# A change to a kernel

A Trainium2 kernel in raw Bass. Each change is traced through the code before it is run; then its result is given, and at the end why.

## The inputs

The reference program's inputs, by name, type and shape:

~~~text
L0_attn_x: float32 [8, 512, 512]
L0_attn_Wq: float32 [512, 1024]
L0_attn_Wk: float32 [512, 256]
L0_attn_Wv: float32 [512, 256]
L0_attn_Wo: float32 [1024, 512]
L0_attn_lambda_q1: float32 [32]
L0_attn_lambda_k1: float32 [32]
L0_attn_lambda_q2: float32 [32]
L0_attn_lambda_k2: float32 [32]
L0_attn_gn_w: float32 [1024]
L0_attn_gn_b: float32 [1024]
L0_ffn_gate_w: float32 [8, 512]
L0_ffn_w_gate: float32 [8, 512, 352]
L0_ffn_w_up: float32 [8, 512, 352]
L0_ffn_w_down: float32 [8, 352, 512]
~~~

## The kernel

This version passes the check below. Parts that the changes do not touch are left out, as marked.

~~~python
from contextlib import ExitStack
import math
import numpy as np
import concourse.bass as bass
from concourse import mybir
F32 = mybir.dt.float32
F32R = mybir.dt.float32r
BF16 = mybir.dt.bfloat16
I32 = mybir.dt.int32
U32 = mybir.dt.uint32
ALU = mybir.AluOpType
ACT = mybir.ActivationFunctionType
AX = mybir.AxisListType.X
P = 128
B, T, D = 8, 512, 512
H, KV, DH = 16, 4, 32
HD = 2 * DH
RK = H // KV
NT = T // P
DC = D // P
FC = H * HD // P
E, TOPK, I = 8, 2, 352
N = B * T
# ... lines 24 to 29 left out
LAMBDA_INIT = 0.8 - 0.6 * math.exp(-0.3 * 0)
NEG = -3.0e38
UNITS = [(0, (0, 1)), (0, (2, 3)), (1, (0, 1)), (1, (2, 3))] + [(i, (h,)) for i in (2, 3) for h in range(RK)]
NU = len(UNITS)
UB = NU * KV
assert UB % 6 == 0
LAG_T, LAG_V = 3, 4
SEQ = [("q", 2), ("q", 3), ("k", 1), ("q", 4), ("q", 5), ("q", 6), ("q", 7), ("k", 0), ("q", 0), ("q", 1), ("v", 0), ("v", 1)]
PER = len(SEQ)
NGRP = PER - 2
HEAD = [("k", 0), ("q", 0), ("q", 1), ("v", 0), ("v", 1)]
# ... lines 41 to 47 stand in the diff
OP0 = 20
for _i in range(NT):
    for _q in range(4):
        TAIL_PE[OP0 + 4 * _i + _q] = [("oproj", _i, _q)]
for _i in range(NT):
    TAIL_PE[OP0 + 19 + _i] = [("xT", _i)]
TAIL_PE[OP0 + 23] = [("logits", 0, 0)]
TAIL_PE[OP0 + 24] = [("logits", 0, 1)]
TAIL_PE[OP0 + 26] = [("rank", 0)]
TAIL_ORDER = [("ctxT", c) for c in range(FC)] + [("gn", 0)] + [("oproj", i) for i in range(NT)] \
    + [("xT", i) for i in range(NT)] + [("logits", 0), ("rank", 0)]
TAIL_N = len(TAIL_ORDER)
def layer_kernel(nc, x, xT_d, wT_d, wv_d, wo_d, lam_d, gnw_d, gnb_d, gate_d, wg_d, wu_d, wd_d,
                 rope_d, ident_d, identb_d, maskb_d, tri_d, avg_d, small_d, plan_d, out):
    x1_dram = nc.dram_tensor("x1_rows", [N, D], F32, kind="Internal").ap()
# ... lines 63 to 68 stand in the diff
            return keep.enter_context(nc.sbuf_tensor(name, shape, dt))
        ident = sbk("ident", [P, P])
        ones = sbk("ones", [P, P])
        slots = sbk("slots", [P, N // P, TOPK], U32)
        wts = sbk("wts", [P, N // P, TOPK])
        msum = sbk("msum", [P, E])
        exp_tab = sbk("exp_tab", [1, MT], I32)
# ... lines 76 to 82 stand in the diff
        with ExitStack() as weights:
            wgu = weights.enter_context(nc.sbuf_tensor("wgu", [P, E * DC * 2 * I], F32))
            wd = weights.enter_context(nc.sbuf_tensor("wd", [P, E * len(IC) * D], F32))
            ew_in = [weights.enter_context(nc.semaphore(f"expert_w_in{e}")) for e in range(E)]
            wgu_v = wgu[:].rearrange("p (e c g i) -> p e c g i", e=E, c=DC, g=2)
            wd_v = wd[:].rearrange("p (e c d) -> p e c d", e=E, c=len(IC))
            def load_weights(sp, e):
                for g, w in enumerate((wg_d, wu_d)):
                    sp.dma_start(wgu_v[:, e, :, g, :], w[e].rearrange("(c p) i -> p c i", p=P)).then_inc(ew_in[e], 16)
                sp.dma_start(wd_v[:, e, 0:2, :], wd_d[e, 0:2 * P].rearrange("(c p) d -> p c d", p=P)).then_inc(ew_in[e], 16)
                sp.dma_start(wd_v[0:I - 2 * P, e, 2, :], wd_d[e, 2 * P:I]).then_inc(ew_in[e], 16)
            plan_block(nc, plan_d, load_weights, xs_dram, ones, msum, slots, out_slots,
                       exp_tab, row_tab)
# ... lines 96 to 102 stand in the diff
            return ctx.enter_context(nc.sbuf_tensor(name, shape, dt))
        def pb(name, shape, dt=F32):
            return ctx.enter_context(nc.psum_tensor(name, shape, dt))
        def sem(name):
            return ctx.enter_context(nc.semaphore(name))
        wqk = [sb(f"wqk{r}", [P, DC, 2, P], F32R) for r in range(2)]
        wv = sb("wv", [P, DC, 2, KV * HD], F32R)
        wo = sb("wo", [P, FC, D])
        gate = sb("gate", [P, DC, E])
        rope_t = sb("rope_t", [P, 4, T])
        identb = sb("identb", [P, P], BF16)
        maskb = sb("maskb", [P, P], BF16)
        tri = sb("tri", [P, P])
        avg = sb("avg", [P, P])
        gnw = sb("gnw", [P, FC])
        gnb = sb("gnb", [P, FC])
        small = sb("small", [P, 2, NT, E])
        lam_in = sb("lam_in", [P, 4, DH])
        lam_pr = sb("lam_pr", [P, 2, DH])
        lam_s = sb("lam_s", [P, 2])
        lam_e = sb("lam_e", [P, 2])
        neg_lam = sb("neg_lam", [P, 1])
        eps_t = sb("eps_t", [P, 1])
# ... lines 126 to 136 stand in the diff
        sums = [sb(f"sums{r}", [P, NT, 2, RK]) for r in range(2)]
        rsum = [sb(f"rsum{r}", [P, NT, 2, RK]) for r in range(2)]
        rho = [sb(f"rho{r}", [P, NT, RK]) for r in range(2)]
        expd = [sb(f"expd{r}", [P, 1024]) for r in range(3)]
        mixed = [sb(f"mixed{r}", [P, 512]) for r in range(3)]
        probsT = [sb(f"probsT{r}", [P, 512]) for r in range(2)]
        ctxn = sb("ctxn", [P, NT, H * HD])
        ctxT = sb("ctxT", [P, FC, T])
        bn = sb("bn", [P, FC, 6])
        st = sb("st", [P, FC, 2])
        st2 = sb("st2", [P, FC, 2])
# ... lines 148 to 175 left out
        prep = pb("prep", [P, 512])
# ... lines 177 to 179 left out
        lam_exp = sem("lam_exp")
        lam_ready = sem("lam_ready")
        xT_in = sem("xT_in")
        xint_in = sem("xint_in")
        xh_ready = sem("xh_ready")
        xl_ready = sem("xl_ready")
        wraw_in = [sem(f"wraw_in{r}") for r in range(4)]
        wh_ready = sem("wh_ready")
        wl_ready = sem("wl_ready")
        wsplit_early = sem("wsplit_early")
        wsplit_stored = sem("wsplit_stored")
# ... lines 191 to 201 stand in the diff
        exp_done = sem("exp_done")
        rsum_step = sem("rsum_step")
        rho_step = sem("rho_step")
        mix_ready = sem("mix_ready")
        pT_full = sem("pT_full")
        pT_out = sem("pT_out")
        ctx_full = sem("ctx_full")
        ctx_scaled = sem("ctx_scaled")
        tail_full = sem("tail_full")
        tail_act = sem("tail_act")
        tail_dve = sem("tail_dve")
# ... lines 213 to 229 left out
        waited = sem("waited")
        def apart(e):
            e.sem_inc(waited, 1)
        def at_least(e, s, v):
            if not isinstance(v, int) or v > 0:
                e.wait_ge(s, v)
        raw_flat = [w[:].rearrange("p a b -> p (a b)") for w in (ctxT, ctxn)]
        GW = DC * P
        def raw_group(i):
            w = raw_flat[i // 8][:, (i % 8) * GW:(i % 8 + 1) * GW]
            return w.rearrange("p (c f) -> p c f", c=DC)
# ... lines 241 to 247 stand in the diff
        RAW = [g for g in WORDER if g != "v"]
        def fill_no(b, idx):
            return LEAD + PER * b + idx + 1
        def group_no(b, idx):
            return LEAD - 2 + NGRP * b + idx
# ... lines 253 to 259 stand in the diff
        DVE_TAIL = [("gn", 0)] + [("oproj", i) for i in range(NT)] + [("logits", 0), ("rank", 0)]
        def tail_bank_free(e, b, *task):
            n = TAIL_ORDER.index(task)
            if n == 0:
                return
            before = TAIL_ORDER[n - 1]
            if before in ACT_TAIL:
                e.wait_ge(tail_act, b * len(ACT_TAIL) + ACT_TAIL.index(before) + 1)
            else:
                e.wait_ge(tail_dve, b * len(DVE_TAIL) + DVE_TAIL.index(before) + 1)
        def batches(eng, body, end):
# ... lines 271 to 275 left out
        def steps(b, first, last):
# ... lines 277 to 282 left out
        def fills(s, last, lag):
            for start, idx in STARTS.items():
                if start == s - lag and not (last and idx >= THIS_BATCH):
                    yield idx
        @block.sync
        def _(sp):
            sp.dma_start(x1[:], xT_d[:, 0]).then_inc(xT_in, 16)
            for i in range(3):
                sp.dma_start(raw_group(i), wT_d[:, i]).then_inc(wraw_in[min(i, 1)], 16)
            for dst, src in ((rope_t[:], rope_d), (lam_in[:], lam_d.unsqueeze(0).broadcast_to([P, 4, DH])),
                             (ident[:], ident_d), (identb[:], identb_d), (maskb[:], maskb_d)):
                sp.dma_start(dst, src).then_inc(consts_in, 16)
            sp.dma_start(raw_v, wv_d).then_inc(wraw_in[2], 16)
            for i in range(3, NGRP):
                sp.dma_start(raw_group(i), wT_d[:, i]).then_inc(wraw_in[3], 16)
# ... lines 298 to 330 stand in the diff
                sp.dma_start(wsplit_dram[:, SEQ.index(g)], HOME[g].bitcast(F32)).then_inc(wsplit_stored, 16)
            for b in range(1, B):
                sp.dma_start(xint_dram[:, b], xT_d[:, b]).then_inc(xint_in, 16)
            sp.wait_ge(wsplit_early, 16 * 2)
            sp.wait_ge(wsplit_stored, 16 * 8)
            def load_x(b):
                at_least(sp, x1_stored, 16 * b)
                apart(sp)
                at_least(sp, scattered, 16 * NT * TOPK * b)
                apart(sp)
                sp.dma_start(x1[:], x[b].rearrange("(i p) d -> p i d", p=P)).then_inc(x_in, 16)
            def store_x1(b):
                sp.wait_ge(x1_ready, NT * (b + 1))
                apart(sp)
                sp.dma_start(x1_dram[bass.ds(b * T, T), :].rearrange("(i p) d -> p i d", p=P), x1[:]) \
                  .then_inc(x1_stored, 16)
            def body(b, first, last):
                for idx, (kind, j) in enumerate(SEQ[:NGRP]):
                    if last and idx >= THIS_BATCH:
                        continue
                    sp.wait_ge(prep_full, fill_no(b, idx))
                    apart(sp)
                    if not (last and idx + 2 >= THIS_BATCH):
                        sp.dma_start(wqk[idx % 2][:].bitcast(F32), wsplit_dram[:, (idx + 2) % NGRP]).then_inc(w_in[idx % 2], 16)
                    if idx == 6 and not last:
                        if first:
                            sp.wait_ge(xint_in, 16 * (B - 1))
# ... lines 358 to 364 stand in the diff
                if not first:
                    store_x1(b - 1)
            def end(b):
                load_x(b - 1)
                store_x1(b - 1)
                sp.wait_ge(x1_stored, 16 * b)
            batches(nc.sync, body, end)
        @block.gpsimd
        def _(pool):
            def take_vals(n, kv):
                if not (isinstance(n, int) and n < KV):
# ... lines 376 to 383 stand in the diff
                nc.gpsimd.tensor_tensor(parts[r2][:, 1, :], turned[:], parts[r2][:, 0, :].bitcast(F32),
                                        ALU.subtract).then_inc(lo_done, 1)
            idx = sb("idx", [P, NT, TOPK], U32)
            idx_copied = sem("idx_copied")
            def take_slots(b):
                pool.wait_ge(slots_ready, b + 1)
                apart(pool)
                nc.gpsimd.tensor_copy(idx[:], slots[:, bass.ds(b * NT, NT), :]).then_inc(idx_copied, 1)
                pool.wait_ge(idx_copied, b + 1)
                pool.wait_ge(x1_ready, NT * (b + 1))
                apart(pool)
            def scatter(i, k):
                nc.gpsimd.indirect_dma_start(
                    xs_dram, bass.IndirectOffsetOnAxis(ap=idx[:, i, k:k + 1], axis=0), x1[:, i, :], None,
# ... lines 398 to 406 stand in the diff
                    if not first and not second:
                        if s == 0:
                            take_slots(b - 2)
                        if s < NT * TOPK:
                            scatter(s // TOPK, s % TOPK)
                    if s == LAG_V + 1 and not first:
                        take_vals(b * KV + KV - 1, KV - 1)
                    if s >= UB - 2 and not last:
                        pool.wait_ge(prep_out, fill_no(b, PER - 1))
                        for k in range(KV - 1):
                            if s == UB - 2 + k // 2:
                                take_vals((b + 1) * KV + k, k)
            def end(b):
                for n in (b - 2, b - 1):
                    take_slots(n)
                    for i in range(NT):
                        for k in range(TOPK):
                            scatter(i, k)
# ... lines 425 to 431 stand in the diff
                take_vals(kv, kv)
            body(0, True, False, False)
            body(1, False, True, False)
            with nc.gpsimd.Fori(2, B - 1) as b:
                body(b, False, False, False)
            body(B - 1, False, False, True)
            end(B)
        @block.tensor
        def _(pe):
            def fill_part(kind, j, part, w, count):
                if part == 0:
                    at_least(pe, prep_out, count - 1)
                if kind == "v":
                    here = slice((2 * j + part) * P, (2 * j + part + 1) * P)
                    o = prep[:, part * KV * HD:(part + 1) * KV * HD]
                    for c in range(DC):
                        nc.tensor.matmul(o, xh[:, c, here], wv[:, c, 0, :], start=(c == 0), stop=False)
                        nc.tensor.matmul(o, xh[:, c, here], wv[:, c, 1, :], start=False, stop=False)
                        mm = nc.tensor.matmul(o, xl[:, c, here], wv[:, c, 0, :], start=False, stop=(c == DC - 1))
                else:
                    for c in range(2 * part, 2 * part + 2):
                        nc.tensor.matmul(prep[:], w[:, c, 0, :], xh[:, c, :], start=(c == 0), stop=False)
                        nc.tensor.matmul(prep[:], w[:, c, 0, :], xl[:, c, :], start=False, stop=False)
                        mm = nc.tensor.matmul(prep[:], w[:, c, 1, :], xh[:, c, :], start=False, stop=(c == DC - 1))
                if part == 1:
                    mm.then_inc(prep_full, 1)
            def scores(b, s, u, kv):
                i, heads = UNITS[s % NU]
                if s % NU == 0:
                    idx = (-1, 1, 4, 6)[kv]
                    for k in (idx, idx - 1):
                        pe.wait_ge(stacked[half(b, k)], stack_total(b, k))
                at_least(pe, exp_done, u - 1)
                slot, w = (256, 256) if i < 2 else (512, P * (i + 1))
                for a, h in enumerate(heads):
                    for c in range(2):
                        o = (2 * a + c) * slot
                        nc.tensor.matmul(S[s % 2][:, o:o + w], qT[kv % 2][:, 2 * h + c, i * P:(i + 1) * P],
                                         kT[kv][:, c, 0:w], start=True, stop=False)
                        mm = nc.tensor.matmul(S[s % 2][:, o + i * P:o + (i + 1) * P], identb[:], maskb[:],
                                              start=False, stop=True)
                mm.then_inc(scores_ready, 1)
            def transposes(sl, u):
                i, heads = UNITS[sl % NU]
                pe.wait_ge(mix_ready, u + 1)
                at_least(pe, pT_out, u)
# ... lines 478 to 483 left out
            def values(sl, u):
# ... lines 485 to 487 left out
                if sl % NU == 0:
                    pe.wait_ge(vals_ready, batch_reg[0] * KV + kv + 1)
                if heads[0] == 0:
                    at_least(pe, ctx_scaled, tiles_before(sl, u))
# ... lines 492 to 497 left out
            def tiles_before(sl, u):
                local = (sl // NU) * NT + UNITS[sl % NU][0]
                if isinstance(u, int):
                    return (u // UB) * KV * NT + local
                return batch_of(u, sl) * (KV * NT) + local
# ... lines 503 to 505 left out
            def tail_task(b, task):
                kind = task[0]
                if kind == "ctxT":
                    c = task[1]
                    if c % (FC // KV) == 0:
                        pe.wait_ge(ctx_scaled, (b * KV + c // (FC // KV) + 1) * NT)
# ... lines 512 to 515 left out
                elif kind == "gn":
# ... lines 517 to 520 left out
                elif kind == "oproj":
# ... lines 522 to 530 left out
                elif kind == "xT":
# ... lines 532 to 534 left out
                    for c in range(DC):
                        mm = nc.tensor.transpose(tail[:, c * P:(c + 1) * P], x1[:, i, c * P:(c + 1) * P], ident[:])
                    mm.then_inc(tail_full, 1)
                elif kind == "logits":
                    if task[2] == 0:
                        tail_bank_free(pe, b, "logits", 0)
                    for i in range(2 * task[2], 2 * task[2] + 2):
                        for c in range(DC):
                            mm = nc.tensor.matmul(tail[:, i * E:(i + 1) * E], ctxT[:, i, c * P:(c + 1) * P],
                                                  gate[:, c, :], start=(c == 0), stop=(c == DC - 1))
# ... lines 545 to 556 left out
            def body(b, first, last):
                batch_reg[0] = b
                for s, kv, u in steps(b, first, last):
# ... lines 560 to 562 left out
                    for idx in fills(s, last, 1):
                        fill_part(*SEQ[idx], 1, wqk[idx % 2][:], fill_no(b, idx))
# ... lines 565 to 567 left out
                    for idx in fills(s, last, 0):
                        if idx == 7:
                            pe.wait_ge(xl_ready, b + 2)
                        if SEQ[idx][0] != "v" and not (first and idx < 2):
                            pe.wait_ge(w_in[idx % 2], 16 * (b * (NGRP // 2) + idx // 2))
                        fill_part(*SEQ[idx], 0, wqk[idx % 2][:], fill_no(b, idx))
# ... lines 574 to 585 left out
            for i, (kind, j) in enumerate(HEAD):
                pe.wait_ge(wl_ready, min(i, LEAD - 2) + 1)
                for part in range(2):
                    fill_part(kind, j, part, HOME.get((kind, j)), i + 1)
# ... lines 590 to 594 left out
        def _(act):
            def take_v(j, count, before):
                act.wait_ge(prep_full, count)
                at_least(act, vals_ready, before)
                nc.scalar.activation(vnext[:, 2 * j:2 * j + 2, :].rearrange("p t f -> p (t f)"), prep[:], ACT.Copy) \
                  .then_inc(prep_out, 1)
            def exps(s, u):
# ... lines 602 to 604 left out
                at_least(act, mix_ready, u - 2)
# ... lines 606 to 613 left out
            def take_probsT(sl, u):
# ... lines 615 to 617 left out
                at_least(act, ctx_full, u - 1)
                nc.scalar.activation(probsT[sl % 2][:, 0:w], PTp[:, 0:w], ACT.Copy).then_inc(pT_out, 1)
            def tail_task(b, task):
                kind = task[0]
                if kind == "ctxT":
# ... lines 623 to 625 left out
                elif kind == "xT":
                    act.wait_ge(tail_full, tail_count(b, *task))
                    nc.scalar.activation(ctxT[:, task[1], :], tail[:], ACT.Copy).then_inc(tail_act, 1)
                elif kind == "gn":
                    act.wait_ge(gvar_ready, b + 1)
                    nc.scalar.activation(gsd[:], gvar[:], ACT.Sqrt, bias=eps_t[:, 0:1]).then_inc(gsd_ready, 1)
                elif kind == "ln":
                    act.wait_ge(mv_ready, b + 1)
                    nc.scalar.activation(xsd[:], mv[:, :, 1], ACT.Sqrt, bias=eps_t[:, 0:1]).then_inc(xsd_ready, 1)
                elif kind == "wt":
# ... lines 636 to 645 left out
            def body(b, first, last):
                for s, kv, u in steps(b, first, last):
# ... lines 648 to 650 left out
                    if s == X_ROUND and not last:
                        round_x(b + 1, xl[:].bitcast(F32))
                    for idx in fills(s, last, 1):
                        if SEQ[idx][0] == "v":
                            take_v(SEQ[idx][1], fill_no(b, idx), (b + 1) * KV)
# ... lines 656 to 670 left out
                if g in (("q", 6), ("q", 7)):
                    act.wait_ge(wsplit_early, 16 * 2)
                    act.wait_ge(prep_full, 2)
                nc.scalar.activation(HOME[g][:, :, 0, :], raw_group(RAW.index(g)), ACT.Copy).then_inc(wh_ready, 1)
            for j in range(2):
                take_v(j, LEAD - 1 + j, 0)
            act.wait_ge(lam_step, 3)
            nc.scalar.activation(lam_e[:], lam_s[:], ACT.Exp).then_inc(lam_exp, 1)
            batches(nc.scalar, body, end)
        @block.vector
        def _(dve):
# ... lines 682 to 690 stand in the diff
                dve.wait_ge(rope_done, n + 1)
                nc.vector.tensor_copy(parts[r2][:, 0, :], turned[:]).then_inc(hi_done, 1)
            def maxes(s, u):
                i, heads = UNITS[s % NU]
                dve.wait_ge(scores_ready, u + 1)
                slot, w, k = (256 if i < 2 else 512), P * (i + 1), 2 * len(heads)
                v = S[s % 2][:, 0:k * slot].rearrange("p (k w) -> p k w", w=slot)[:, :, 0:w]
                nc.vector.tensor_reduce(neg_max[s % 3][:, 0:k], v, AX, ALU.max, negate=True).then_inc(max_ready, 1)
            def inverse_sums(sl, u):
                i, heads = UNITS[sl % NU]
                kv = sl // NU
# ... lines 702 to 705 left out
            def ratios(sl, u):
# ... lines 707 to 711 left out
                nc.vector.scalar_tensor_tensor(out=rr[:, i, h0:h0 + nh], in0=L[:, i, 0, h0:h0 + nh],
                                               scalar=neg_lam[:, 0:1], in1=Q[:, i, 1, h0:h0 + nh],
                                               op0=ALU.mult, op1=ALU.mult).then_inc(rho_step, 1)
            def mix(sl, u):
# ... lines 716 to 719 left out
                at_least(dve, pT_full, u - 2)
                for a, h in enumerate(heads):
                    e1 = expd[sl % 3][:, 2 * a * slot:2 * a * slot + w]
                    e2 = expd[sl % 3][:, (2 * a + 1) * slot:(2 * a + 1) * slot + w]
                    ins = nc.vector.scalar_tensor_tensor(out=mixed[sl % 3][:, a * 256:a * 256 + w], in0=e2,
                                                         scalar=rr[:, i, h:h + 1], in1=e1, op0=ALU.mult, op1=ALU.add)
                ins.then_inc(mix_ready, 1)
            def scale_out(b, sl, u):
# ... lines 728 to 732 left out
                if i == 0 and not (isinstance(b, int) and b == 0):
                    dve.wait_ge(tail_full, tail_count(b - 1, "ctxT", (kv + 1) * (FC // KV) - 1))
                nc.vector.tensor_tensor(ctxn[:, i, kv * RK * HD:(kv + 1) * RK * HD].rearrange("p (h d) -> p h d", h=RK),
                                        O[:], rsum[kv % 2][:, i, 0, :].unsqueeze(2).broadcast_to([P, RK, HD]),
                                        ALU.mult).then_inc(ctx_scaled, 1)
# ... lines 738 to 743 left out
            def tail_work(b, what, j):
                if what == "bn":
                    dve.wait_ge(tail_act, b * len(ACT_TAIL) + j + 1)
                    ins = nc.vector.bn_stats(out=bn[:, j, :], in_=ctxT[:, j, :])
                    if j == FC - 1:
                        link(b, ins)
                        apart(dve)
                elif what == "gstats":
# ... lines 752 to 755 left out
                    link(b, nc.vector.tensor_tensor(st2[:, :, 1], st[:, :, 0], st[:, :, 0], ALU.mult))
                    nc.vector.tensor_tensor(st2[:, :, 1], st2[:, :, 1], st[:, :, 1], ALU.add).then_inc(st_ready, 1)
                elif what == "gvar":
# ... lines 759 to 762 left out
                    link(b, nc.vector.tensor_tensor(gvar[:], gst[:, :, 0], gst[:, :, 0], ALU.mult))
                    nc.vector.tensor_tensor(gvar[:], gst[:, :, 1], gvar[:], ALU.subtract).then_inc(gvar_ready, 1)
                elif what == "gaffine":
                    dve.wait_ge(gsd_ready, b + 1)
                    link(b, nc.vector.reciprocal(grs[:], gsd[:]))
                    link(b, nc.vector.scalar_tensor_tensor(out=gsc[:], in0=grs[:], scalar=1.0 - LAMBDA_INIT, in1=gnw[:],
                                                           op0=ALU.mult, op1=ALU.mult))
                    link(b, nc.vector.tensor_tensor(gms[:], gst[:, :, 0], gsc[:], ALU.mult))
                    link(b, nc.vector.scalar_tensor_tensor(out=gbi[:], in0=gnb[:], scalar=1.0 - LAMBDA_INIT, in1=gms[:],
                                                           op0=ALU.mult, op1=ALU.subtract))
                elif what == "norm":
                    ins = nc.vector.tensor_scalar(ctxT[:, j, :], ctxT[:, j, :], gsc[:, j:j + 1], gbi[:, j:j + 1],
                                                  ALU.mult, ALU.add)
                    if j == FC - 1:
                        ins.then_inc(norm_ready, 1)
                elif what == "resid":
# ... lines 779 to 784 left out
                    apart(dve)
# ... lines 786 to 788 left out
                elif what == "ln":
# ... lines 790 to 792 left out
                    nc.vector.tensor_scalar(x1[:, j, :], x1[:, j, :], mv[:, j, 0:1], xrs[:, j:j + 1],
                                            ALU.subtract, ALU.mult).then_inc(x1_ready, 1)
                elif what == "route":
# ... lines 796 to 798 left out
                    apart(dve)
# ... lines 800 to 802 left out
                    apart(dve)
# ... lines 804 to 813 left out
                elif what == "slots":
# ... lines 815 to 818 left out
                    for k in range(TOPK):
                        nc.vector.tensor_tensor(pr[:, k], rank[:], pick[:, k], ALU.mult)
                    link(b, nc.vector.tensor_reduce(msum_t[:], member[:].rearrange("p i e -> p e i"), AX, ALU.add))
                    nc.vector.tensor_tensor(msum[:], msum[:], msum_t[:], ALU.add)
                    here = bass.ds(b * NT, NT)
                    link(b, nc.vector.tensor_reduce(slotf[:].rearrange("p k i -> p (k i)"),
                                                    pr[:].rearrange("p k i e -> p (k i) e"), AX, ALU.add))
                    nc.vector.tensor_copy(slots[:, here, :], slotf[:].rearrange("p k i -> p i k")).then_inc(slots_ready, 1)
                    dve.wait_ge(ed_ready, b + 1)
                    link(b, nc.vector.tensor_scalar(ed1[:], ed[:], 1.0, None, ALU.add))
                    link(b, nc.vector.reciprocal(wts[:, here, 0], ed1[:]))
                    nc.vector.tensor_tensor(wts[:, here, 1], ed[:], wts[:, here, 0], ALU.mult)
# ... lines 831 to 836 left out
            for i in range(NT):
                mine.setdefault(OP0 + 4 * i + 3, []).append(("resid", i))
            for i in range(NT):
                mine.setdefault(OP0 + 17 + i // 2, []).append(("ln", i))
            mine[OP0 + 24] = [("route", 0)]
            mine[OP0 + 26] = [("slots", 0)]
            def body(b, first, last):
                links[0] = 0
                for s, kv, u in steps(b, first, last):
                    if lagged(b, s, LAG_V + 1, first):
                        scale_out(b if s > LAG_V else b - 1, *lagged(b, s, LAG_V + 1, first))
# ... lines 848 to 854 stand in the diff
                        mix(*lagged(b, s, 2, first))
                    if lagged(b, s, 1, first):
                        ratios(*lagged(b, s, 1, first))
                    for idx in fills(s, last, 1):
                        if SEQ[idx][0] != "v":
                            rotate(group_no(b, idx), fill_no(b, idx), SEQ[idx][0])
                    if s == X_LOW and not last:
                        low_x(b + 1, xl[:].bitcast(F32))
                    if not first:
                        for what, j in mine.get(s, []):
# ... lines 865 to 885 left out
                g = WORDER[i]
                dve.wait_ge(wh_ready, i + 1)
                if g == "v":
                    raw, home = raw_v, wv[:]
                else:
                    raw, home = raw_group(RAW.index(g)), HOME[g]
                nc.vector.tensor_tensor(home[:, :, 1, :], raw, home[:, :, 0, :].bitcast(F32), ALU.subtract).then_inc(wl_ready, 1)
            for i in range(3):
                low_w(i)
            dve.wait_ge(consts_in, 16 * NCONST)
# ... lines 896 to 902 stand in the diff
            nc.vector.tensor_tensor(lam_pr[:], lv[:, :, 0], lv[:, :, 1], ALU.mult).then_inc(lam_step, 1)
            dve.wait_ge(lam_step, 2)
            nc.vector.tensor_reduce(lam_s[:], lam_pr[:], AX, ALU.add).then_inc(lam_step, 1)
            dve.wait_ge(lam_exp, 1)
            nc.vector.scalar_tensor_tensor(out=neg_lam[:], in0=lam_e[:, 1:2], scalar=-LAMBDA_INIT, in1=lam_e[:, 0:1],
                                           op0=ALU.add, op1=ALU.subtract).then_inc(lam_ready, 1)
            dve.wait_ge(lam_ready, 1)
            batches(nc.vector, body, end)
def plan_block(nc, plan_d, load_weights, xs_dram, ones, msum, slots, out_slots, exp_tab, row_tab):
    with ExitStack() as ctx:
        def sb(name, shape, dt=F32):
            return ctx.enter_context(nc.sbuf_tensor(name, shape, dt))
        def sem(name):
            return ctx.enter_context(nc.semaphore(name))
# ... lines 917 to 955 left out
        def _(pool):
            pool.wait_ge(pad_ready, 1)
            for e in range(E):
                nc.gpsimd.indirect_dma_start(xs_dram, bass.IndirectOffsetOnAxis(ap=padi[:, e:e + 1], axis=0),
# ... lines 960 to 962 left out
        def _(dve):
# ... lines 964 to 979 left out
            link(nc.vector.tensor_scalar(gap[:], nt[:], float(P), -float(R), ALU.mult, ALU.add))
            for e in range(1, E):
                ins = nc.vector.tensor_scalar(hop[:, e - 1, :], sf[:], float(e * R), gap[:, e - 1:e], ALU.is_ge, ALU.mult)
# ... lines 983 to 986 left out
            link(nc.vector.tensor_tensor(cp[:], incl, nt[0:1, :].unsqueeze(1).broadcast_to([1, E, E]), ALU.mult))
            link(nc.vector.tensor_reduce(ci[:], cp[:], AX, ALU.add))
            link(nc.vector.tensor_tensor(ge[:], kio, ci[:].unsqueeze(1).broadcast_to([1, MT, E]), ALU.is_ge))
            link(nc.vector.tensor_tensor(gn[:], ge[:], nt[0:1, :].unsqueeze(1).broadcast_to([1, MT, E]), ALU.mult))
            nc.vector.tensor_reduce(ek[:], ge[:], AX, ALU.add)
            link(nc.vector.tensor_reduce(sk[:], gn[:], AX, ALU.add))
            link(nc.vector.tensor_scalar(live[:], ge[:, :, E - 1], -1.0, 1.0, ALU.mult, ALU.add))
            link(nc.vector.tensor_tensor(jk[:], kio[:, :, 0], sk[:], ALU.subtract))
            link(nc.vector.tensor_tensor(jk[:], jk[:], live[:], ALU.mult))
            link(nc.vector.tensor_tensor(ek[:], ek[:], live[:], ALU.mult))
            link(nc.vector.tensor_scalar(rk[:], ek[:], float(R), None, ALU.mult))
            link(nc.vector.scalar_tensor_tensor(out=rk[:], in0=jk[:], scalar=float(P), in1=rk[:],
                                                op0=ALU.mult, op1=ALU.add))
            nc.vector.tensor_copy(exp_tab[:], ek[:])
            link(nc.vector.tensor_copy(row_tab[:], rk[:]))
def expert_block(nc, wgu, wd, ew_in, load_weights, xs_dram, ys_dram, x1_dram, x_early, x_early_in, ident, exp_tab, row_tab):
    with ExitStack() as ctx:
        def sb(name, shape, dt=F32):
            return ctx.enter_context(nc.sbuf_tensor(name, shape, dt))
        def pb(name, shape):
            return ctx.enter_context(nc.psum_tensor(name, shape, F32))
        def sem(name):
            return ctx.enter_context(nc.semaphore(name))
# ... lines 1010 to 1036 left out
        def _(sp):
            def load(k, r, wait):
# ... lines 1039 to 1041 left out
                sp.dma_start(xin[r][:], xs_dram[bass.ds(row, P), :]).then_inc(rows_in[r], 16)
# ... lines 1043 to 1049 left out
            with nc.sync.Fori(E - 1, E - 1 + EARLY) as m:
# ... lines 1051 to 1053 left out
                sp.dma_start(x_early[:, bass.ds(t, 1), :].rearrange("p a d -> p (a d)"),
                             x1_dram[bass.ds(t * P, P), :]).then_inc(x_early_in, 16)
# ... lines 1056 to 1096 left out
        def _(pe):
            def expert(k):
                return nc.tensor.value_load(exp_tab[0:1, bass.ds(k, 1)], min_val=0, max_val=E - 1)
            def x_transpose(k, r):
                pe.wait_ge(rows_in[r], fills(k, r))
                if not (isinstance(k, int) and k == 0):
                    pe.wait_ge(xT_out, k)
                for c in range(DC):
                    mm = nc.tensor.transpose(xTp[:, c * P:(c + 1) * P], xin[r][:, c * P:(c + 1) * P], ident[:])
                mm.then_inc(xT_full, 1)
            def fills(k, r):
                return 16 * (k // 2 + 1) if isinstance(k, int) else (k - r) * 8 + 16
            def gate_up(k, r, half, e):
                if half == 0:
# ... lines 1111 to 1114 left out
                ps = (G, U)[half][r]
                for c in range(DC):
                    mm = nc.tensor.matmul(ps[:, 0:I], xinT[r][:, c * P:(c + 1) * P],
                                          wgu[:, bass.ds(e * (DC * GU) + (c * GU + half * I), I)],
                                          start=(c == 0), stop=(c == DC - 1))
                mm.then_inc((g_full, gu_full)[half], 1)
# ... lines 1121 to 1136 left out
            def step(k, r, last=False):
                if not last:
# ... lines 1139 to 1141 left out
                if not last:
# ... lines 1143 to 1158 left out
            step(MT - 1, 1, last=True)
        @block.vector
        def _(dve):
            def hidden(k, r):
# ... lines 1163 to 1166 left out
                nc.vector.tensor_tensor(hid[r][:], U[r][:, 0:I], sg[r][:], ALU.mult).then_inc(hid_ready, 1)
# ... lines 1168 to 1194 left out
def combine_block(nc, x1_dram, ys_dram, slots, wts, x_early, x_early_in, out):
    NTT = N // P
    with ExitStack() as ctx:
        def sb(name, shape, dt=F32):
            return ctx.enter_context(nc.sbuf_tensor(name, shape, dt))
        def sem(name):
            return ctx.enter_context(nc.semaphore(name))
# ... lines 1202 to 1205 left out
        idx = [sb(f"cidx{r}", [P, TOPK], U32) for r in range(G)]
# ... lines 1207 to 1226 left out
        def apart(e):
            e.sem_inc(waited, 1)
# ... lines 1229 to 1232 left out
        def _(sp):
            with nc.sync.Fori(1, rounds) as m:
                for r in range(G):
                    t = m * G + r
                    sp.wait_ge(idx_ready, t + 1)
                    sp.dma_start(x_late[:, bass.ds(t - G, 1), :].rearrange("p a d -> p (a d)"),
                                 x1_dram[bass.ds(t * P, P), :]).then_inc(x_in[r], 16)
        @block.gpsimd
        def _(pool):
            def gather(t, r, wait):
                if wait:
                    pool.wait_ge(summed, t - G + 1)
                    apart(pool)
# ... lines 1246 to 1248 left out
                apart(pool)
# ... lines 1250 to 1283 left out
        def _(dve):
# ... lines 1285 to 1287 left out
            def add_first(m, r):
# ... lines 1289 to 1296 left out
                nc.vector.scalar_tensor_tensor(out=res[r][:], in0=ya[r][:, 0, :], scalar=weights(t)[:, 0:1], in1=xr,
                                               op0=ALU.mult, op1=ALU.add).then_inc(first_added, 1)
            def add_second(t, r):
                dve.wait_ge(first_added, t + 1)
                nc.vector.scalar_tensor_tensor(out=res[r][:], in0=ya[r][:, 1, :], scalar=weights(t)[:, 1:2],
                                               in1=res[r][:], op0=ALU.mult, op1=ALU.add).then_inc(summed, 1)
# ... lines 1303 to 1305 left out
            def moments(t, r):
                dve.wait_ge(bn_done, t + 1)
                apart(dve)
# ... lines 1309 to 1312 left out
            def offset(t, r):
                dve.wait_ge(rs_ready, t + 1)
                nc.vector.scalar_tensor_tensor(out=nb[r][:], in0=mv[r][:, 0:1], scalar=-1.0, in1=rs[r][:],
                                               op0=ALU.mult, op1=ALU.mult).then_inc(nb_ready, 1)
# ... lines 1317 to 1338 left out
def kernel(L0_attn_x, L0_attn_Wq, L0_attn_Wk, L0_attn_Wv, L0_attn_Wo, L0_attn_lambda_q1, L0_attn_lambda_k1,
# ... lines 1340 to 1344 left out
    def c(a):
        return np.ascontiguousarray(np.asarray(a))
    x = c(L0_attn_x)
    Wq, Wk = (c(a).reshape(DC, P, -1, P).transpose(1, 2, 0, 3) for a in (L0_attn_Wq, L0_attn_Wk))
    arrays = {
        "x": x,
        "xT": c(x.reshape(B, T, DC, P).transpose(3, 0, 2, 1)),
        "wT": c(np.stack([(Wq if g[0] == "q" else Wk)[:, g[1]] for g in HEAD[:3] + SEQ[:7]], axis=1)),
        "wv": c(c(L0_attn_Wv).reshape(DC, P, KV * HD).transpose(1, 0, 2)),
        "wo": c(c(L0_attn_Wo).reshape(FC, P, D).transpose(1, 0, 2)),
        "lam": c(np.stack([c(L0_attn_lambda_q1), c(L0_attn_lambda_k1), c(L0_attn_lambda_q2), c(L0_attn_lambda_k2)])),
        "gnw": c(c(L0_attn_gn_w).reshape(FC, P).T),
        "gnb": c(c(L0_attn_gn_b).reshape(FC, P).T),
        "gate": c(c(L0_ffn_gate_w).T.reshape(DC, P, E).transpose(1, 0, 2)),
        "wg": c(L0_ffn_w_gate),
        "wu": c(L0_ffn_w_up),
        "wd": c(L0_ffn_w_down),
    }
# ... lines 1363 to 1369 stand in the diff
    eye = np.eye(P, dtype=np.float32)
    arrays["ident"] = eye
    arrays["identb"] = eye.astype(ml_dtypes.bfloat16)
    arrays["maskb"] = np.where(np.arange(P)[None, :] > np.arange(P)[:, None], NEG, 0.0).astype(ml_dtypes.bfloat16)
    arrays["tri"] = (np.arange(P)[:, None] < np.arange(P)[None, :]).astype(np.float32)
    same = np.arange(P)[:, None] // HD == np.arange(P)[None, :] // HD
    arrays["avg"] = (same / HD).astype(np.float32)
    en = np.arange(E, dtype=np.float32)
    arrays["small"] = c(np.broadcast_to(np.stack([en, en * R])[None, :, None, :], (P, 2, NT, E)))
    region = en[None, :] * R + np.arange(P, dtype=np.float32)[:, None]
    incl = (np.arange(E)[None, :] <= np.arange(E)[:, None]).astype(np.float32).reshape(1, -1)
    kio = np.repeat(np.arange(MT, dtype=np.float32), E).reshape(1, -1)
    rest = np.concatenate([np.zeros((1, E), np.float32), incl, kio, kio], axis=1)
    arrays["plan"] = c(np.concatenate([region, np.broadcast_to(rest, (P, rest.shape[1]))], axis=1).astype(np.float32))
    nc = _bacc.Bacc("TRN2", target_bir_lowering=False, num_devices=1)
    names = ["x", "xT", "wT", "wv", "wo", "lam", "gnw", "gnb", "gate", "wg", "wu", "wd", "rope",
             "ident", "identb", "maskb", "tri", "avg", "small", "plan"]
    args = [nc.dram_tensor(f"in_{n}", arrays[n].shape, mybir.dt.from_np(arrays[n].dtype), kind="ExternalInput").ap()
            for n in names]
    o = nc.dram_tensor("out_y", (B, T, D), F32, kind="ExternalOutput").ap()
# ... lines 1390 to 1392 left out
~~~

## The check

Each version is built for the chip and then run in the instruction-level simulator with its race detector on. The run must end, and the outputs must be finite and agree with the reference within bounds. A version can fail by a data race, a semaphore race, a deadlock, NaN or inf, wrong values, a read of memory that it has not written, or a refusal by the build. The simulator fills memory that was never written with NaN and refuses most reads of bytes that still belong to an earlier tile.

## Change 1, to the kernel above

~~~diff
--- before.py
+++ after.py
@@ -41,7 +41,7 @@
 LEAD = len(HEAD)
 STARTS = {0: 0, 4: 1, 8: 2, 12: 3, 16: 4, 24: 5, 27: 6, 33: 7, 36: 8, 39: 9, 42: 10, 44: 11}
 THIS_BATCH = 7
-GROUP_BYTES = 256
+GROUP_COUNT = 64
 X_ROUND, X_LOW = 31, 32
 TAIL_PE = {c + 3: [("ctxT", c)] for c in range(FC)}
 TAIL_PE[13] = [("gn", 0)]
@@ -63,6 +63,7 @@
     xs_dram = nc.dram_tensor("expert_in_rows", [E * R, D], F32, kind="Internal").ap()
     ys_dram = nc.dram_tensor("expert_out_rows", [MT * P, D], F32, kind="Internal").ap()
     wsplit_dram = nc.dram_tensor("wqk_split", [P, NGRP, DC, 2, P], F32, kind="Internal").ap()
+    parts_dram = nc.dram_tensor("parts_rows", [2, 2, P, T], F32, kind="Internal").ap()
     xint_dram = nc.dram_tensor("xT_rows", [P, B, DC, T], F32, kind="Internal").ap()
     with ExitStack() as keep:
         def sbk(name, shape, dt=F32):
@@ -76,7 +77,7 @@
         row_tab = sbk("row_tab", [1, MT], I32)
         out_slots = sbk("out_slots", [P, N // P, TOPK], U32)
         attention_block(nc, x, xT_d, wT_d, wv_d, wo_d, lam_d, gnw_d, gnb_d, gate_d, rope_d,
-                        ident_d, identb_d, maskb_d, tri_d, avg_d, small_d, x1_dram, xs_dram, wsplit_dram, xint_dram,
+                        ident_d, identb_d, maskb_d, tri_d, avg_d, small_d, x1_dram, xs_dram, wsplit_dram, parts_dram, xint_dram,
                         ident, ones, slots, wts, msum)
         x_early = sbk("x_early", [P, EARLY, D])
         x_early_in = keep.enter_context(nc.semaphore("x_early_in"))
@@ -96,7 +97,7 @@
             expert_block(nc, wgu, wd, ew_in, load_weights, xs_dram, ys_dram, x1_dram, x_early, x_early_in, ident, exp_tab, row_tab)
         combine_block(nc, x1_dram, ys_dram, out_slots, wts, x_early, x_early_in, out)
 def attention_block(nc, x, xT_d, wT_d, wv_d, wo_d, lam_d, gnw_d, gnb_d, gate_d, rope_d,
-                    ident_d, identb_d, maskb_d, tri_d, avg_d, small_d, x1_dram, xs_dram, wsplit_dram, xint_dram,
+                    ident_d, identb_d, maskb_d, tri_d, avg_d, small_d, x1_dram, xs_dram, wsplit_dram, parts_dram, xint_dram,
                     ident, ones, slots, wts, msum):
     with ExitStack() as ctx:
         def sb(name, shape, dt=F32):
@@ -126,11 +127,11 @@
         xh = sb("xh", [P, DC, T], F32R)
         xl = sb("xl", [P, DC, T], F32R)
         turned = sb("turned", [P, T])
-        crossed = sb("crossed", [P, T])
         swapped = sb("swapped", [P, T])
         parts = [sb(f"parts{r}", [P, 2, T], F32R) for r in range(2)]
         qT = [sb(f"qT{r}", [P, 2 * RK, T], F32R) for r in range(2)]
-        kT = [sb(f"kT{r}", [P, 2, T], F32R) for r in range(KV)]
+        kT_all = sb("kT", [P, KV, 2, T], F32R)
+        kT = [kT_all[:, r] for r in range(KV)]
         vnext = sb("vnext", [P, NT, KV * HD])
         vals = [sb(f"vals{r}", [P, NT, HD]) for r in range(KV)]
         neg_max = [sb(f"neg_max{r}", [P, 4]) for r in range(3)]
@@ -191,11 +192,12 @@
         w_in = [sem(f"wqk_in{r}") for r in range(2)]
         prep_full = sem("prep_full")
         prep_out = sem("prep_out")
-        swapped_in = sem("swapped_in")
+        rope_step = sem("rope_step")
         rope_done = sem("rope_done")
         vals_ready = sem("vals_ready")
         hi_done = sem("hi_done")
         lo_done = sem("lo_done")
+        parts_out = [sem(f"parts_out{r}") for r in range(2)]
         stacked = [sem(f"stacked{r}") for r in range(2)]
         scores_ready = sem("scores_ready")
         max_ready = sem("max_ready")
@@ -241,7 +243,7 @@
         raw_v = raw_flat[1][:, 4 * GW:4 * GW + DC * KV * HD].rearrange("p (c f) -> p c f", c=DC)
         in_qT = [qT[1][:, 2 * i:2 * i + 2, :].rearrange("p a t -> p (a t)").rearrange("p (c s f) -> p c s f", c=DC, s=2)
                  for i in range(4)]
-        in_kT = [kT[i][:].rearrange("p a t -> p (a t)").rearrange("p (c s f) -> p c s f", c=DC, s=2) for i in (2, 3)]
+        in_kT = [kT[i].rearrange("p a t -> p (a t)").rearrange("p (c s f) -> p c s f", c=DC, s=2) for i in (2, 3)]
         HOME = {("k", 0): in_kT[0], ("q", 0): in_kT[1], ("q", 1): in_qT[0], ("q", 2): wqk[0][:], ("q", 3): wqk[1][:],
                 ("k", 1): in_qT[1], ("q", 4): in_qT[2], ("q", 5): in_qT[3], ("q", 6): in_kT[0], ("q", 7): in_kT[1]}
         WORDER = [("k", 0), ("q", 0), ("q", 1), "v"] + SEQ[:7]
@@ -253,7 +255,7 @@
         def half(b, idx):
             return (LEAD - 2 + idx) % 2
         def stack_total(b, idx):
-            return GROUP_BYTES * (NGRP // 2 * b + (LEAD - 2 + idx) // 2 + 1)
+            return GROUP_COUNT * (NGRP // 2 * b + (LEAD - 2 + idx) // 2 + 1)
         def tail_count(b, *task):
             return b * TAIL_N + TAIL_ORDER.index(task) + 1
         ACT_TAIL = [("ctxT", c) for c in range(FC)] + [("xT", i) for i in range(NT)]
@@ -298,33 +300,28 @@
             for dst, src in ((avg[:], avg_d), (tri[:], tri_d), (gnw[:], gnw_d), (gnb[:], gnb_d), (small[:], small_d),
                              (gate[:], gate_d), (wo[:], wo_d)):
                 sp.dma_start(dst, src).then_inc(consts_in, 16)
-            def swap(n, fill):
-                sp.wait_ge(prep_out, fill)
-                apart(sp)
-                for k in range(2):
-                    sp.dma_start(swapped[k:P:2, :], crossed[1 - k:P:2, :]).then_inc(swapped_in, 16)
             def spread(b, idx, kind, j, n, r2, free):
-                at_least(sp, scores_ready, free)
-                apart(sp)
                 for side, done in ((0, hi_done), (1, lo_done)):
                     sp.wait_ge(done, n + 1)
                     apart(sp)
-                    for r in range(4):
-                        if kind == "q":
-                            dst = qT[j // 2 % 2][:, 4 * (j % 2) + r, :]
-                            blocks = (0, 1) if side == 0 else (2, 3)
-                        else:
-                            dst = kT[2 * j + r // 2][:, r % 2, :]
-                            blocks = (0, 2) if side == 0 else (1, 3)
-                        for k in blocks:
-                            sp.dma_start(dst[k * DH:(k + 1) * DH, :].bitcast(F32),
-                                         parts[r2][r * DH:(r + 1) * DH, side, :].bitcast(F32)).then_inc(stacked[r2], 16)
+                    sp.dma_start(parts_dram[r2, side], parts[r2][:, side, :].bitcast(F32)).then_inc(parts_out[r2], 16)
+                at_least(sp, scores_ready, free)
+                apart(sp)
+                sp.wait_ge(parts_out[r2], stack_total(b, idx) // 2)
+                apart(sp)
+                for k in range(4):
+                    here = slice(k * DH, (k + 1) * DH)
+                    if kind == "q":
+                        side, dst = k // 2, qT[j // 2 % 2][here, 4 * (j % 2):4 * (j % 2) + 4, :]
+                    else:
+                        side, dst = k % 2, kT_all[here, 2 * j:2 * j + 2].rearrange("p a c t -> p (a c) t")
+                    sp.dma_start(dst.bitcast(F32), parts_dram[r2, side].rearrange("(r p) t -> p r t", p=DH)) \
+                      .then_inc(stacked[r2], 16)
             for i, g in enumerate(HEAD[:LEAD - 2]):
                 sp.wait_ge(wl_ready, i + 1)
                 sp.dma_start(wsplit_dram[:, SEQ.index(g)], HOME[g].bitcast(F32)) \
                   .then_inc(wsplit_early if i < 2 else wsplit_stored, 16)
             for i, (kind, j) in enumerate(HEAD[:LEAD - 2]):
-                swap(i, i + 1)
                 spread(0, i, kind, j, i, i % 2, 0)
             for g in SEQ[:7]:
                 sp.wait_ge(wl_ready, WORDER.index(g) + 1)
@@ -358,7 +355,6 @@
                         sp.dma_start(xl[:].bitcast(F32), xint_dram[:, b + 1]).then_inc(xT_in, 16)
                     kv_of = 0 if idx < 2 else 1 if idx < 5 else 2 if idx < 7 else 3
                     free = (b * KV + kv_of) * NU if kind == "q" else (b * KV + (0 if j == 1 else 2)) * NU
-                    swap(group_no(b, idx), fill_no(b, idx))
                     spread(b, idx, kind, j, group_no(b, idx), half(b, idx), free)
                     if idx == 1 and not first:
                         load_x(b - 1)
@@ -376,8 +372,11 @@
                     pool.wait_ge(ctx_full, (n - KV + 1) * NU)
                 apart(pool)
                 nc.gpsimd.tensor_copy(vals[kv][:], vnext[:, :, kv * HD:(kv + 1) * HD]).then_inc(vals_ready, 1)
-            def add_swapped(n):
-                pool.wait_ge(swapped_in, 32 * (n + 1))
+            def rope(n, fill, kind):
+                sin = rope_t[:, 1 if kind == "q" else 3, :]
+                pool.wait_ge(prep_out, fill)
+                nc.gpsimd.tensor_tensor(swapped[:], swapped[:], sin, ALU.mult).then_inc(rope_step, 1)
+                pool.wait_ge(rope_step, n + 1)
                 nc.gpsimd.tensor_tensor(turned[:], turned[:], swapped[:], ALU.add).then_inc(rope_done, 1)
             def low_part(n, r2):
                 pool.wait_ge(hi_done, n + 1)
@@ -398,9 +397,9 @@
                 ).then_inc(scattered, 16)
             def body(b, first, second, last):
                 for s, kv, u in steps(b, first, last):
-                    for idx in fills(s, last, 2):
+                    for idx in fills(s, last, 1):
                         if SEQ[idx][0] != "v":
-                            add_swapped(group_no(b, idx))
+                            rope(group_no(b, idx), fill_no(b, idx), SEQ[idx][0])
                     for idx in fills(s, last, 3):
                         if SEQ[idx][0] != "v":
                             low_part(group_no(b, idx), half(b, idx))
@@ -425,7 +424,7 @@
                 pool.wait_ge(scattered, 16 * b * NT * TOPK)
             pool.wait_ge(consts_in, 16 * NCONST)
             for i in range(LEAD - 2):
-                add_swapped(i)
+                rope(i, i + 1, HEAD[i][0])
                 low_part(i, i % 2)
             pool.wait_ge(prep_out, LEAD)
             for kv in range(KV):
@@ -682,9 +681,9 @@
             def rotate(n, fill, kind):
                 dve.wait_ge(prep_full, fill)
                 at_least(dve, lo_done, n)
-                cos, sin = (0, 1) if kind == "q" else (2, 3)
-                nc.vector.tensor_tensor(turned[:], prep[:], rope_t[:, cos, :], ALU.mult)
-                nc.vector.tensor_tensor(crossed[:], prep[:], rope_t[:, sin, :], ALU.mult).then_inc(prep_out, 1)
+                cos = rope_t[:, 0 if kind == "q" else 2, :]
+                nc.vector.tensor_tensor(turned[:], prep[:], cos, ALU.mult)
+                nc.vector.stream_shuffle(swapped[:], prep[:], [i ^ 1 for i in range(32)]).then_inc(prep_out, 1)
             def high_part(n, r2, total):
                 at_least(dve, stacked[r2], total)
                 apart(dve)
@@ -848,7 +847,7 @@
                     maxes(s, u)
                     for idx in fills(s, last, 3):
                         if SEQ[idx][0] != "v":
-                            high_part(group_no(b, idx), half(b, idx), stack_total(b, idx) - GROUP_BYTES)
+                            high_part(group_no(b, idx), half(b, idx), stack_total(b, idx) - GROUP_COUNT)
                     if lagged(b, s, 1, first):
                         inverse_sums(*lagged(b, s, 1, first))
                     if lagged(b, s, 2, first):
@@ -896,7 +895,7 @@
             for i in range(LEAD - 2):
                 rotate(i, i + 1, HEAD[i][0])
                 low_w(3 + i)
-                high_part(i, i % 2, GROUP_BYTES * (i // 2))
+                high_part(i, i % 2, GROUP_COUNT * (i // 2))
             for i in range(6, len(WORDER)):
                 low_w(i)
             lv = lam_in[:].rearrange("p (c two) d -> p c two d", two=2)
@@ -1363,7 +1362,7 @@
     inv = (np.float32(1.0) / np.power(np.float32(10000.0), np.arange(0, DH, 2, dtype=np.float32) / np.float32(DH))).astype(np.float32)
     fr = (np.arange(T, dtype=np.float32)[:, None] * inv[None, :]).astype(np.float32)
     ang = np.repeat(fr.astype(np.float64).T, 2, axis=0)
-    sign = np.where(np.arange(DH) % 2 == 0, 1.0, -1.0)[:, None]
+    sign = np.where(np.arange(DH) % 2 == 0, -1.0, 1.0)[:, None]
     cs, sn = np.cos(ang), sign * np.sin(ang)
     tables = np.stack([cs / math.sqrt(DH), sn / math.sqrt(DH), cs, sn], axis=1)
     arrays["rope"] = c(np.tile(tables, (P // DH, 1, 1)).astype(np.float32))
~~~

### Trace

1. Hunks in the diff's order.
- `GROUP_BYTES = 256` becomes `GROUP_COUNT = 64`, the per-group total on `stacked`.
- New DRAM tensor `parts_dram [2, 2, P, T]`, passed into `attention_block`.
- `crossed` goes. `kT_all [P, KV, 2, T]` replaces four `kT` tensors, and `kT[r]` is a view of it.
- Semaphore `swapped_in` goes; `rope_step` and `parts_out[0..1]` arrive.
- `in_kT` drops a `[:]`; `stack_total` uses the new constant.
- Sync: `swap` goes, and `spread` now stores two sides to `parts_dram`, waits on `parts_out[r2]`, then issues four loads on `stacked[r2]`. Both `swap` calls go.
- Pool: `add_swapped` becomes `rope` (multiply by sin, then add), at lag 1 instead of 2.
- Vector: `rotate` uses `stream_shuffle` from `prep` into `swapped`; `high_part` totals use the new constant.
- Host: the sign of the sin table flips.

2. Rotary values. The old code multiplied by sin at the source partition and then swapped neighbours; the new code swaps first and multiplies at the destination. Even row 0 needs x0·cos − x1·sin. The mask `[i ^ 1 for i in range(32)]` puts x1 on row 0, and the new sign there is −1.0. Odd row 1 gets x1·cos + x0·sin. The table is tiled every DH = 32 rows, so each 32-row group agrees. Values are consistent.

3. Operand legality. `stream_shuffle` reads `prep` (PSUM, fp32) and writes `swapped` (SBUF, fp32) on the Vector engine, which may read PSUM; the Trainium skill's VectorE page lists STREAM_SHUFFLE as a permutation with a program at 1×. The Pool multiply takes only `swapped` and `rope_t`, both in SBUF, so the ban on Pool touching PSUM is respected.

4. Is `swapped` ordered between Vector and Pool? Group n: the shuffle increments `prep_out`, and Pool does `pool.wait_ge(prep_out, fill)`. `turned` is written by the preceding Vector instruction, and that engine's queue is strict FIFO, so its write precedes the shuffle's completion. The next overwrite is in `rotate(n+1)`, behind `at_least(dve, lo_done, n + 1)`. `lo_done` follows `low_part(n)`, which waits `hi_done`, which follows `dve.wait_ge(rope_done, n + 1)`. The Pool add has therefore finished. Between the two Pool instructions stands `pool.wait_ge(rope_step, n + 1)`, with one increment per group. Ordered.

5. Is `prep` released too early? `prep_out` is raised by the shuffle, the last reader of `prep`, and the multiply into `turned` stands before it. `fill_part` waits `prep_out` at count − 1. Nothing changes there.

6. Stacking layout. For q the old blocks were (0, 1) for side 0 and (2, 3) for side 1; new `side = k // 2`. For k the old blocks were (0, 2) and (1, 3); new `side = k % 2`. The old destination row `r` went to `4 * (j % 2) + r`, or to `kT[2 * j + r // 2][:, r % 2]`; the new slice of four, and the `p (a c) t` view of `kT_all[here, 2j:2j+2]`, walk the same r. The source view `(r p) t -> p r t` with p = 32 is on the DRAM side, so no SBUF pattern steps partitions in a later dim. Shapes are [32, 4, 512] on both sides.

7. Totals on `stacked`. Four DMAs at 16 make 64 per group. `stack_total` is 64 · (5b + (3 + idx)//2 + 1). Scores for kv = 0 in batch 0 use idx −1 and −2. For idx −1, `half` is 2 % 2 = 0 and the total 64 · 2 = 128, for groups 0 and 2. For idx −2, half is 1 and the total 64, for group 1. So the formula counts `idx` as an index in `SEQ`, with the three head groups at −3, −2, −1.

8. Does the new wait on `parts_out` use the same numbering? The line is `sp.wait_ge(parts_out[r2], stack_total(b, idx) // 2)`. Per group, two DMAs at 16 make 32, so half of 64 per group is the right rate. First trip in `body`: b = 0, idx = 0 has `group_no` 3 and r2 = 1. Groups 1 and 3 give 64 on `parts_out[1]`, and the wait is 64 · (3//2 + 1) / 2 = 64. At b = 1, idx = 9, group 22 has r2 = 0; the even groups 0 to 22 are twelve, giving 384, and the wait is 64 · (5 + 6 + 1) / 2 = 384. The body calls agree.

9. The head calls: `for i, (kind, j) in enumerate(HEAD[:LEAD - 2]): spread(0, i, kind, j, i, i % 2, 0)`. Here `idx` is i, that is 0, 1, 2, not −3, −2, −1. The old `spread` never read `b` or `idx`, so the value had no effect; now it does.
- Trip i = 0: r2 = 0. The two stores raise `parts_out[0]` to 32. The wait is `stack_total(0, 0) // 2` = 64 · ((5 − 2 + 0)//2 + 1) / 2 = 128 / 2 = 64.
- Trip i = 1, if it came, would want 64 · 3 / 2 = 96 on `parts_out[1]` with 32 there.

10. Can something else raise `parts_out[0]` to 64? The name is new in this diff, and its only increment is the store inside `spread`, on the sync queue. The next store to r2 = 0 is in trip i = 2, issued by the same queue behind this wait. No other engine touches the name. The sync sequencer stands at 32 against 64 for ever.

11. Is that wait truly reached? Before it, sync needs `wl_ready` 3 for the early weight stores, then `hi_done` and `lo_done` at 1 for group 0. Vector runs `low_w` for 0 to 2, then `rotate(0)`, `low_w(3)`, `high_part(0, 0, 0)`; Pool runs `rope(0)` and `low_part(0, 0)`. None of these waits on the head's stacking, and the constants and raw weights are issued earlier on sync. `at_least(sp, scores_ready, 0)` is skipped. Both stores go out, then the wait blocks.

12. What follows the block? `stacked[0]` stays 0, so `high_part(2, 0, 64)` blocks Vector, and Pool blocks in `low_part(2, 0)` on `hi_done`. Tensor cannot pass the scores wait on 128. No engine can free sync.

13. Anything earlier? The `parts_dram` rows for r2 = 0 are written once and not read before the block. `swapped` and `turned` are ordered by step 4. `high_part` for groups 0 and 1 writes distinct `parts` buffers. The `kT_all` loads for group 0 are never issued, so the `HOME` weights held there stay intact. Removing `crossed` frees 2 KiB per partition, so space is not under pressure.

14. Weighing: the mismatch in steps 9 and 10 is certain on every schedule and met in the first head group, before any output is produced. No race, illegal operand or wrong value was found ahead of it. The forecast is a run that stops with sync waiting for 64 on `parts_out[0]`, a deadlock.

Verdict before the run: it deadlocks (chance of passing: 3 in 100).

### Result

The version deadlocked.

~~~text
DeadlockException: Deadlock detected!
simulate(): machine quiescent with 18 timeline(s) still parked — deadlock:
  Core 0: SP waits for an instruction of its own.
  The program has branches, so an instruction said to be still to come may never run.
  Core 0: SP is stuck at I-90 (EventSemaphore, just before kernel.py:318): parts_out0 (Sem125) is 32 and must be >= 64. SP I-110 (DMACopy, kernel.py:307) would add 16, but comes 16 instructions after this wait, on the same engine; 27 more instructions would add to it.
  Core 0: PL is stuck at I-773 (TensorTensor, kernel.py:383): hi_done (Sem123) is 2 and must be >= 3. DVE I-6352 (TensorCopy, kernel.py:691) would add 1, but comes 1 instru
~~~

## Trying a fix

Steps 9 and 10 found this fault: the message's SP wait for `parts_out0` >= 64 with the value at 32 is the head's trip i = 0, counted by `stack_total(0, 0) // 2`. `PL` waiting for `hi_done` >= 3 with 2 there is `low_part(2, 0)` from step 12; its line is cut short.

~~~diff
--- before.py
+++ after.py
@@ -323,5 +323,5 @@
                   .then_inc(wsplit_early if i < 2 else wsplit_stored, 16)
             for i, (kind, j) in enumerate(HEAD[:LEAD - 2]):
-                spread(0, i, kind, j, i, i % 2, 0)
+                spread(0, i - (LEAD - 2), kind, j, i, i % 2, 0)
             for g in SEQ[:7]:
                 sp.wait_ge(wl_ready, WORDER.index(g) + 1)
~~~

The head trips now pass -3, -2 and -1, so the waits are 32, 32 and 64, equal to the stores issued on each `parts_out`. The calls in `body` already agreed. Reuse of `parts_dram` and `parts` is held by the `stacked` wait in `high_part`. The remaining risk is a fault after the head that the block hid, in the lag 1 `rope` or the merged `kT_all` loads; the printed order shows none. Chance of passing: 88 in 100.

The patched version passed the check.

The run confirms that the head's shifted index was what blocked the run of change 1; the patched version was not run on a chip. The patch cures the fault: each head wait now asks for the stores issued so far on its own semaphore, and still precedes the loads. It adds no wait, gives up no overlap and keeps all of the change. The calls in `body` need no mending.

## Why change 1 failed

The deciding rule comes from the code and the message: an increment queued behind a wait on the same sequencer cannot release it. Before the change these lines were protected because `spread` ignored `b` and `idx`, and its waits used `n` and `free`. A chip would hang too (not run); the Trainium skill's page on debugging hangs names unsatisfiable semaphore waits as a cause.

The trace in hindsight. The forecast was right. Step 9 decided it, by comparing the head's index with the one that the formula expects, and step 10 by showing that nothing else raises the semaphore. Recounted, the targets of steps 8 and 9 stand. A reason in step 13 is wrong: group 0 would load into `kT[0]` and `kT[1]`, while `HOME` uses `kT[2]`, `kT[3]`, `qT[1]` and `wqk`, so those weights would stay intact even if the loads were issued; the forecast does not rest on it. The pass of the patched version, which leaves those lines alone, supports in the simulator the rotary signs, the ordering of `swapped` and the stacking layout of steps 2, 4 and 6.

To carry over. When a helper begins to use a parameter that it formerly ignored, recompute the value at every call site, prologue calls first, and compare each wait target with the increments that can arrive before the wait passes: those issued ahead of it on the same queue, and those of other engines that do not themselves depend on it.
